# A change to a kernel

A Trainium2 kernel in Tile. Each change is traced through the code before it is run; then its result is given, and at the end why.

## The inputs

From the reference program:

~~~python
kernel_name = 'mk_gnn_ffn_d1_gnn_r8_7ced3d'
~~~

The reference program's inputs, by name, type and shape:

~~~text
x: float32 [12500, 256]
src: int32 [200000]
dst: int32 [200000]
L0_gnn_W1: float32 [256, 256]
L0_gnn_b1: float32 [256]
L0_gnn_W2: float32 [256, 256]
L0_gnn_b2: float32 [256]
L0_gnn_W3: float32 [256, 256]
L0_gnn_b3: float32 [256]
L0_ffn_attention_mask: float32 [8, 1, 1, 512]
L0_ffn_wr: float32 [256, 1]
L0_ffn_br: float32 [1]
L0_ffn_w1: float32 [256, 1024]
L0_ffn_b1: float32 [1024]
L0_ffn_w2: float32 [1024, 256]
L0_ffn_b2: float32 [256]
~~~

## The kernel

This version passes the check below. Parts that the changes do not touch are left out, as marked.

~~~python
import math
from contextlib import ExitStack
import concourse.bass as bass
import concourse.tile as tile
from concourse import mybir
from concourse._compat import with_exitstack
from concourse.bass import ds
F32 = mybir.dt.float32
BF16 = mybir.dt.bfloat16
I32 = mybir.dt.int32
AF = mybir.ActivationFunctionType
OP = mybir.AluOpType
AX = mybir.AxisListType
DVE = mybir.EngineType.DVE
P = 128
N = 12500
D = 256
E = 200000
H = 4 * D
NB = (N + P - 1) // P
TAIL = N - (NB - 1) * P
GT = 4
GE = GT * P
NT = (E + P - 1) // P
NG = (NT + GT - 1) // GT
TC = (NT + P - 1) // P
UG = (E + NB * (GE - 1)) // GE
UT = UG * GT
# ... lines 29 to 33 left out
GP = 8
GQ = (NG + GP - 1) // GP
GC = P // GP
# ... lines 37 to 39 left out
SC = 32
# ... lines 41 to 44 left out
HOT = NP * WB
PASSES = (3, NP, 2)
BUILT = (3, 1, 0)
# ... lines 48 to 50 left out
U = P // 2
CHUNKS = (128, 128, 24, 10, 6, 4) + 10 * (2,)
PAIRED = 5
# ... lines 54 to 65 left out
R = 16
KEPT = 88
YB = 9
PARTS = 3
# ... lines 70 to 89 left out
):
# ... lines 91 to 93 left out
    const = ctx.enter_context(tc.tile_pool(name="const", bufs=1))
    small = ctx.enter_context(tc.tile_pool(name="small", bufs=2))
    dram = ctx.enter_context(tc.tile_pool(name="dram", bufs=1, space=bass.MemoryType.DRAM))
    slots = dram.tile([P * UT, 2], I32, name="slots")
    counts = [dram.tile([NS, P, 2 * WB, HB * U], BF16, name=f"counts{p}") for p in range(NP)]
# ... lines 99 to 103 left out
    iota = const.tile([P, P], F32, name="iota")
    nc.gpsimd.iota(iota, pattern=[[1, P]], base=0, channel_multiplier=0, allow_small_or_imprecise_dtypes=True)
    iota_h = const.tile([P, P], BF16, name="iota_h")
    nc.vector.tensor_copy(iota_h, iota)
    iota_g = const.tile([P, P, GT], BF16, name="iota_g")
    nc.vector.tensor_copy(iota_g, iota[:, :, None].to_broadcast([P, P, GT]))
    col_less = const.tile([P, P], F32, name="col_less")
    nc.gpsimd.iota(col_less, pattern=[[1, P]], base=0, channel_multiplier=-1, allow_small_or_imprecise_dtypes=True)
    pcol = const.tile([P, 1], F32, name="pcol")
    nc.gpsimd.iota(pcol, pattern=[[0, 1]], base=0, channel_multiplier=1, allow_small_or_imprecise_dtypes=True)
    ident = const.tile([P, P], F32, name="ident")
    nc.vector.tensor_scalar(ident, col_less, 0.0, None, op0=OP.is_equal)
    before = const.tile([P, P], F32, name="before")
    nc.vector.tensor_scalar(before, col_less, 0.0, None, op0=OP.is_gt)
    ones = const.tile([P, P], F32, name="ones")
    nc.vector.memset(ones, 1.0)
    eps = const.tile([P, 1], F32, name="eps")
    nc.vector.memset(eps, EPS)
    mean = const.tile([P, NB], F32, name="mean")
    rstd = const.tile([P, NB], F32, name="rstd")
    weight = const.tile([P, NB], F32, name="weight")
    dis = const.tile([P, NB], F32, name="dis")
    of_graph = ExitStack()
    graph = of_graph.enter_context(tc.tile_pool(name="graph", bufs=1))
    idx = graph.tile([P, UT], I32, name="idx")
    lo = graph.tile([P, UT], BF16, name="lo")
    here = graph.tile([P, UG], F32, name="here")
    there = graph.tile([P, UG], F32, name="there")
    block_at = graph.tile([1, UG], I32, name="block_at")
    ring_at = graph.tile([1, NG], I32, name="ring_at")
    cnt = graph.tile([P, NB], F32, name="cnt")
    unruly = graph.tile([1, 1], I32, name="unruly")
    bad = const.tile([P, 9], F32, name="bad")
    nc.vector.memset(bad, 0.0)
    begin = graph.tile([P, HOT], I32, name="begin")
# ... lines 139 to 150 stand in the diff
    nc.vector.tensor_scalar(odd_i, prow, 1, None, op0=OP.bitwise_and)
    odd = graph.tile([P, 1], F32, name="odd")
    nc.vector.tensor_copy(odd, odd_i)
    odd_at = graph.tile([P, 1], F32, name="odd_at")
    nc.vector.tensor_scalar(odd_at, odd, float(NB), None, op0=OP.mult)
    own_half = graph.tile([P, P], F32, name="own_half")
    nc.vector.tensor_scalar(own_half, iota, float(U), None, op0=OP.is_ge)
    nc.vector.tensor_scalar(own_half, own_half, odd, None, op0=OP.is_equal)
    pair = graph.tile([P, U], F32, name="pair")
    half_row = graph.tile([P, 1], F32, name="half_row")
    nc.vector.tensor_tensor(half_row, pcol, odd, OP.subtract)
    nc.vector.tensor_scalar(half_row, half_row, 0.5, None, op0=OP.mult)
    nc.vector.tensor_scalar(pair, iota[:, :U], half_row, None, op0=OP.is_equal)
    layer_w = ((gw1, gb1), (gw2, gb2), (gw3, gb3))
    def layer_product(pool, i):
        wt = pool.tile([P, DC, D], F32, name="gw", bufs=1)
        nc.scalar.dma_start(wt, layer_w[i][0].rearrange("(c p) f -> p c f", p=P))
        return wt
    def on_all(pool, v, n, name):
        t = pool.tile([P, n], F32, name=name, bufs=1)
        nc.scalar.dma_start(t, rows(v, n))
        return t
    def groups():
        b = 0
        while b < NB:
            n = min(GB, NB - b)
            if b + n == NB and TAIL < P and n > 1:
                n -= 1
            yield b, n
            b += n
# ... lines 181 to 216 left out
    def in_lanes(steps):
        lanes = []
        steps = iter(steps)
        while True:
            lanes = [lane for lane in lanes if next(lane, "end") != "end"]
            lane = next(steps, None)
            if lane is not None:
                next(lane)
                lanes.append(lane)
            elif not lanes:
                break
    of_first = ExitStack()
    first_pool = of_first.enter_context(tc.tile_pool(name="first", bufs=2))
    x_all = first_pool.tile([P, NB + 1, D], F32, name="x_all", bufs=1)
    CC = (GQ + GC - 1) // GC
    first_of = first_pool.tile([P, CC], I32, name="first_of", bufs=1)
    nc.vector.memset(first_of, 0)
    with nc.allow_non_contiguous_dma(reason="one target of each group"):
# ... lines 235 to 245 left out
    dt = first_pool.tile([P, TC * P], F32, name="dt", bufs=1)
    sf = first_pool.tile([P, TC, P], F32, name="sf", bufs=1)
    high = first_pool.tile([P, GT, GQ * GP], BF16, name="high", bufs=1)
    digit = first_pool.tile([P, GT, GQ * GP], BF16, name="digit", bufs=1)
    nc.gpsimd.memset(high, -1.0)
# ... lines 251 to 258 left out
    nc.vector.tensor_scalar(own_group, iota[:, :GP], p_f[:, 0:1], None, op0=OP.is_equal)
    own_digit = first_pool.tile([P, 16], F32, name="own_digit", bufs=1)
    nc.vector.tensor_scalar(own_digit, iota[:, :16], p_f[:, 1:2], None, op0=OP.is_equal)
# ... lines 262 to 264 left out
    with ExitStack() as s:
        edges = s.enter_context(tc.tile_pool(name="tiles", bufs=1))
        psum = s.enter_context(tc.tile_pool(name="ps_tiles", bufs=2, space=bass.MemoryType.PSUM))
        nc.gpsimd.memset(lo, -1.0)
        of = []
        full = TC * P if E == TC * P * P else (TC - 1) * P
        for k, (v, fill) in enumerate(((dst, -1), (src, 0))):
            raw = edges.tile([P, TC, P], I32, name=f"raw{k}")
            if full < NT:
                nc.gpsimd.memset(raw[:, TC - 1, :], fill)
            nc.sync.dma_start(raw[:, : full // P, :], v[: full * P].rearrange("(c t e) -> t c e", t=P, e=P))
            more = E // P - full
            if more:
                nc.sync.dma_start(
                    raw[:more, TC - 1, :], v[full * P : (full + more) * P].rearrange("(t e) -> t e", e=P)
                )
            if ER:
                nc.sync.dma_start(
                    raw[more : more + 1, TC - 1, :ER], v[E - ER : E].rearrange("(t e) -> t e", t=1)
                )
            rawf = edges.tile([P, TC, P], F32, name=f"rawf{k}") if k == 0 else sf
            (nc.vector if k == 0 else nc.gpsimd).tensor_copy(rawf, raw)
            of.append(rawf)
        load_x(x_all)
        for c in range(0, TC, 4):
            n = min(4, TC - c)
# ... lines 291 to 296 left out
        di = edges.tile([P, TC * P], I32, name="di")
# ... lines 298 to 300 left out
        hi_i = edges.tile([P, NG * GT], I32, name="hi_i")
        nc.vector.memset(hi_i[:, NT:], -1)
        nc.vector.tensor_scalar(hi_i[:, :NT], li, 3, None, op0=OP.logical_shift_right)
        by_place = lambda t: t.rearrange("p (g j) -> p j g", j=GT)
        nc.vector.tensor_copy(high[:, :, :NG], by_place(hi_i))
        lo_i = edges.tile([P, NG * GT], I32, name="lo_i")
# ... lines 307 to 309 left out
        if ER:
            no = edges.tile([P, 1], F32, name="no")
            nc.vector.tensor_scalar(no, dt[:, NT - 1 : NT], 0.0, float(2 * P), op0=OP.min, op1=OP.mult)
            at = (NT - 1) % GT
            nc.vector.tensor_tensor(
                high[:, at, NG - 1 : NG], high[:, at, NG - 1 : NG], no, OP.add
# ... lines 316 to 326 left out
    for first in range(0, FROM_DVE, 26):
        end = min(first + 26, FROM_DVE)
        of_x.append((first, end, *first_stats(first_pool, x_all, first, end), OP.add))
    def last_stats():
# ... lines 331 to 337 left out
        of_x.append((FROM_DVE, NB, mv[:, :, 0], sd, OP.subtract))
    sq = graph.tile([P, NB], F32, name="sq")
# ... lines 340 to 342 left out
    with ExitStack() as s:
        hot = s.enter_context(tc.tile_pool(name="hot0", bufs=2))
        edges = s.enter_context(tc.tile_pool(name="count", bufs=1))
# ... lines 346 to 348 left out
        nc.vector.tensor_copy(iota_q, iota[:, :16, None].to_broadcast([P, 16, GP]))
# ... lines 350 to 352 left out
        for q0, q1 in ((0, half), (half, GQ)):
            n = q1 - q0
            for j in range(GT):
                of_q = lambda t: t[:, j, q0 * GP : q1 * GP].rearrange("p (q g) -> p q g", g=GP)[:, :, None, :]
                t_h = hot.tile([P, GQ - half, 16, GP], BF16, name="t_h")
                nc.vector.tensor_tensor(
                    t_h[:, :n], of_q(high).to_broadcast([P, n, 16, GP]),
                    iota_q[:, None, :, :].to_broadcast([P, n, 16, GP]), OP.is_equal,
                )
                t_d = hot.tile([P, GQ - half, GP, GP], BF16, name="t_d")
                nc.vector.tensor_tensor(
                    t_d[:, :n], of_q(digit).to_broadcast([P, n, GP, GP]),
                    iota_q[:, None, :GP, :].to_broadcast([P, n, GP, GP]), OP.is_equal,
                )
                for k in range(n):
                    q = q0 + k
                    nc.tensor.matmul(
# ... lines 370 to 372 left out
                        stop=(j == GT - 1 and (q % per_bank == per_bank - 1 or q == GQ - 1)),
# ... lines 374 to 376 left out
        per = edges.tile([P, CC, P], F32, name="per")
# ... lines 378 to 380 left out
        for c in range(CC):
            k0, n = c * GC, min(GC, GQ - c * GC)
            own = hot.tile([P, GC * GP, GP], F32, name="own_c", bufs=1)
            nc.vector.tensor_tensor(
                own[:, : n * GP, :], flat[:, k0 : k0 + n].rearrange("p k d g -> p (k d) g"),
                own_group[:, None, :].to_broadcast([P, n * GP, GP]), OP.mult,
            )
            of_c = hot.tile([P, GC, GP], F32, name="of_c")
            nc.vector.tensor_reduce(
                of_c[:, :n].rearrange("p k d -> p (k d)"), own[:, : n * GP, :], AX.X, OP.add
            )
            wide = hot.tile([P, GC, 16, GP], F32, name="wide")
            nc.vector.tensor_tensor(
                wide[:, :n], of_c[:, :n, None, :].to_broadcast([P, n, 16, GP]),
                own_digit[:, None, :, None].to_broadcast([P, n, 16, GP]), OP.mult,
# ... lines 396 to 401 left out
            nc.vector.tensor_copy(per[:, c, :], p_per[:, c, :])
        low = edges.tile([P, CC], I32, name="low")
        nc.vector.tensor_scalar(low, first_of, P - 1, None, op0=OP.bitwise_and)
        lowf = edges.tile([P, CC], F32, name="lowf")
        nc.vector.tensor_copy(lowf, low)
# ... lines 407 to 412 left out
        for g in range(CC):
            for k, op in ((0, OP.is_ge), (1, OP.is_lt)):
                at = edges.tile([P, NB], F32, name=f"at_b{g}{k}")
                nc.vector.tensor_scalar(at, iota[:, :NB], blkf[:, k, g : g + 1], None, op0=OP.is_equal)
                part = edges.tile([P, P], F32, name=f"part{g}{k}")
                nc.vector.tensor_scalar(part, iota, lowf[:, g : g + 1], None, op0=op)
                parts[g, k] = at, part
        pdeg = pairs_of.rearrange("p m k d g -> p (m k d g)")[:, :NB]
        for g in range(CC):
            for k in range(2):
                at, part = parts[g, k]
                nc.vector.tensor_tensor(part, part, per[:, g, :], OP.mult)
                nc.tensor.matmul(pdeg, part, at, start=(g == 0 and k == 0), stop=(g == CC - 1 and k == 1))
# ... lines 426 to 428 left out
    def group_starts(work, psum):
        p0 = psum.tile([P, NG], F32, name="p0")
        nc.tensor.matmul(p0, ones[0:1, :], dt[0:1, 0 : NG * GT : GT], start=True, stop=True)
# ... lines 432 to 436 left out
        nc.vector.tensor_scalar(block_at[:, :NG], b0, float(NB - 1), float(D), op0=OP.min, op1=OP.mult)
        slot_b = work.tile([1, NG], I32, name="slot_b")
        nc.vector.tensor_scalar(slot_b, b0, R - 1, None, op0=OP.bitwise_and)
        nc.vector.tensor_scalar(ring_at, slot_b, float(D), None, op0=OP.mult)
# ... lines 441 to 446 left out
        nc.vector.tensor_scalar(there[:, :NG], rf, pcol, None, op0=OP.is_gt)
        yield
        for c in range(0, TC, 4):
            n = min(4, TC - c)
# ... lines 451 to 458 left out
        far = work.tile([P, NG, GT], F32, name="far")
        nc.vector.tensor_tensor(
            far, dt[:, : NG * GT].rearrange("p (g t) -> p g t", t=GT),
            p0[:, :, None].to_broadcast([P, NG, GT]), OP.subtract,
# ... lines 463 to 465 left out
        nc.vector.scalar_tensor_tensor(farf, farf, -float(P - 1), farf, op0=OP.add, op1=OP.mult)
        if NT < NG * GT:
# ... lines 468 to 471 left out
        nc.vector.tensor_reduce(bad[:, 0:1], farf, AX.X, OP.max)
# ... lines 473 to 476 left out
        for e in sorted(set(ends)):
            if groups_done(e) < NG:
                nc.vector.memset(least[:, groups_done(e) : groups_done(e) + 1], float(e * P))
        nc.vector.tensor_tensor(least, p0[0:1, :], least, OP.is_lt)
        nc.vector.tensor_reduce(bad[0:1, 8:9], least, AX.X, OP.max)
        yield
        for k, h in enumerate(sorted(set(PASSES))):
            t = first_group(h * WB) * GT
            nc.vector.tensor_scalar(bad[:, 2 + k : 3 + k], dt[:, t - 1 : t], float(h * WB * P), None, op0=OP.is_ge)
        yield
    def sort_edges():
        with ExitStack() as s:
            edges = s.enter_context(tc.tile_pool(name="edges", bufs=1))
            hot = s.enter_context(tc.tile_pool(name="hot", bufs=2))
            work = s.enter_context(tc.tile_pool(name="work", bufs=2))
            slot = edges.tile([P, UT, 2], I32, name="slot")
# ... lines 493 to 514 left out
            if ER:
                sent = edges.tile([P, 1], F32, name="sent")
                nc.vector.tensor_scalar(sent, pcol, float(ER), float(2 * NB), op0=OP.is_ge, op1=OP.mult)
# ... lines 518 to 521 left out
            def one_hot(of, c, n, width, name):
                t = hot.tile([P, HC if name != "rank" else RC, width], BF16, name=f"oh_{name}")
                nc.vector.tensor_tensor(
                    t[:, :n, :],
                    of[:, c : c + n, None].to_broadcast([P, n, width]),
                    iota_h[:, None, :width].to_broadcast([P, n, width]),
                    OP.is_equal,
# ... lines 529 to 531 left out
            with tc.tile_pool(name="ps_deg", bufs=1, space=bass.MemoryType.PSUM) as psum:
# ... lines 533 to 543 left out
                nc.vector.tensor_scalar(n_i[:NB], pn[:NB], float(GE - 1), None, op0=OP.add)
# ... lines 545 to 550 left out
                nc.vector.tensor_scalar(base, pb, float(GE), None, op0=OP.mult)
# ... lines 552 to 556 left out
                nc.gpsimd.iota(past, pattern=[[1, UG]], base=0, channel_multiplier=0, allow_small_or_imprecise_dtypes=True)
# ... lines 558 to 560 left out
                nc.vector.tensor_scalar(block_at, pu, float(NB - 1), float(D), op0=OP.min, op1=OP.mult)
            nc.vector.memset(here, 1.0)
            nc.vector.memset(there, 0.0)
            psum = s.enter_context(tc.tile_pool(name="ps_sort", bufs=2, space=bass.MemoryType.PSUM))
            def rank(c, n, base, pos):
                oh = one_hot(hi, c, n, NB, "rank")
                pr = psum.tile([P, RC + 1, NB], F32, name="pr")
                nc.tensor.matmul(
                    pr[:, : n + 1, :], ones[0:1, :], base[:, None, :].to_broadcast([1, n + 1, NB]), start=True, stop=False
# ... lines 570 to 574 left out
                nc.scalar.copy(nxt, pr[0:1, n, :])
                own = hot.tile([P, RC, NB], F32, name="own")
                nc.vector.tensor_tensor(own[:, :n, :], pr[:, :n, :], oh[:, :n, :], OP.mult)
                nc.vector.tensor_reduce(pos, own[:, :n, :], AX.X, OP.add)
                return nxt
            scattered = []
            def scatter(c, n, pos):
                pi = hot.tile([P, 3, SC], I32, name="pi")
# ... lines 583 to 585 left out
                at = hot.tile([P, SC], I32, name="at")
                nc.vector.scalar_tensor_tensor(
                    at[:, :n], pi[:, 1, :n], float(UT), pi[:, 2, :n], op0=OP.mult, op1=OP.add
                )
                for j in range(n):
                    m = ER if c + j == EC else P
                    st = nc.gpsimd.indirect_dma_start(
                        out=slots,
                        out_offset=bass.IndirectOffsetOnAxis(ap=at[:m, j : j + 1], axis=0),
# ... lines 595 to 599 left out
                    scattered.append(st.ins.name)
            for c in range(0, NCOL, SC):
                n = min(SC, NCOL - c)
                pos = hot.tile([P, SC], F32, name="pos")
# ... lines 604 to 613 left out
    def begins(work, psum):
# ... lines 615 to 618 left out
        pa = psum.tile([P, HOT], F32, name="pa_b")
        nc.tensor.matmul(pa, before, cnt[:, :HOT], start=True, stop=False)
        nc.tensor.matmul(pa, total[:NB].to_broadcast([NB, P]), before[:NB, :HOT], start=False, stop=True)
        yield
        reach = work.tile([P, HOT], F32, name="reach")
        nc.vector.tensor_scalar(reach, pa, float(E - P * len(CHUNKS)), None, op0=OP.is_gt)
        nc.vector.tensor_reduce(bad[:, 4:5], reach, AX.X, OP.max)
        nc.vector.tensor_scalar(begin, pa, float(E - P * len(CHUNKS)), None, op0=OP.min)
        for c in range(1, len(CHUNKS)):
            nc.vector.tensor_scalar(more_at[:, c - 1 : c], begin[:, 0:1], float(c * P), None, op0=OP.add)
        yield
        cap = work.tile([P, HOT], F32, name="cap")
        nc.vector.memset(cap[:, 1:PAIRED], float(P))
        nc.vector.memset(cap[:, PAIRED:], float(U))
        have = work.tile([P, len(CHUNKS)], F32, name="have")
        for c, m in enumerate(CHUNKS):
            nc.vector.memset(have[:, c : c + 1], float(m))
        yield
        nc.vector.tensor_scalar(have, have, pcol, float(P), op0=OP.is_gt, op1=OP.mult)
        nc.vector.tensor_reduce(cap[:, 0:1], have, AX.X, OP.add)
        over = work.tile([P, HOT], F32, name="over")
        nc.vector.tensor_scalar(cap[:, 0:1], cap[:, 0:1], -1.0, None, op0=OP.add)
        nc.vector.tensor_tensor(over, cnt[:, :HOT], cap, OP.is_gt)
        nc.vector.tensor_reduce(bad[:, 5:6], over, AX.X, OP.max)
# ... lines 643 to 650 left out
    def sums_of(i, b, n, work, sums):
# ... lines 652 to 659 left out
        at = b % R if kind == "ring" else b
        nc.vector.tensor_tensor(own[:, :n, :], own[:, :n, :], t[:, at : at + n, :], OP.add)
        if kind == "ring" and at == 0:
# ... lines 663 to 666 left out
    def next_rows(i, b, n, pools, sums):
        work, turn, prod, w = pools
# ... lines 669 to 692 left out
        else:
            nc.scalar.copy(zt[:, :n], pt[:, :n])
# ... lines 695 to 709 left out
        nc.scalar.copy(parts[:, :n, 0, :], own[:, :n, :])
# ... lines 711 to 713 left out
        nc.scalar.copy(parts[:, :n, 1, :], rest[:, :n, :])
# ... lines 715 to 725 left out
    def first_table_beside(w, of):
        with ExitStack() as s:
            pools = (*after_pools(s, 3, 2), {"w": w})
            work = s.enter_context(tc.tile_pool(name="starts", bufs=1))
            psum = s.enter_context(tc.tile_pool(name="ps_starts", bufs=1, space=bass.MemoryType.PSUM))
            def steps():
                for k, (b, n) in enumerate(pairs(0)):
# ... lines 733 to 740 left out
    def last_rows(b, n, pools, sums, ffn_work, kept, kept_rows, ffns):
        work, turn, prod, w = pools
# ... lines 743 to 750 left out
        keep = kept is not None and b >= KEPT
        both = kept.tile([P, n, 2, D], F32, name=f"both{b}") if keep else ffn_work.tile([P, 2, 2, D], F32, name="both", bufs=3)
# ... lines 753 to 784 left out
        zt = kept.tile([P, DC, n, P], F32, name=f"zt{b}") if keep else ffn_work.tile([P, DC, 2, P], F32, name="zt", bufs=3)
        nc.scalar.copy(zt[:, :, :n, :], pt[:, :, :n, :])
        ffns.append((b, n, zt, both, keep))
        if keep:
            kept_rows[b] = n, both
        yield
    def ffn_rows(b, n, zt, both, keep, w, work, prod):
        ht = work.tile([P, HK, 2 * P], F32, name="ht")
        for k0 in range(0, HK, 2):
            ph = prod.tile([P, 2, 2 * P], F32, name="ph3", bufs=2)
            for k in range(k0, k0 + 2):
                for c in range(DC):
                    nc.tensor.matmul(
                        ph[:, k - k0, : n * P], w["1"][:, c, k * P : (k + 1) * P], zt[:, c, :n, :],
                        start=(c == 0), stop=(c == DC - 1),
                    )
                nc.scalar.activation(
                    ht[:, k, : n * P], ph[:, k - k0, : n * P], AF.Gelu_apprx_tanh, bias=w["b1"][:, k : k + 1]
                )
            yield
        py = prod.tile([P, 2, D], F32, name="py", bufs=1)
# ... lines 806 to 815 left out
        if not keep:
# ... lines 817 to 825 left out
    def sum_groups(i, g0, g1, last, to, msg, work, psum, beside=None):
        kind, t = to
        tf = t.rearrange("p b d -> p (b d)")
        for g in range(g0, g1):
            if (g - g0) % VG == 0:
                n = min(VG, g1 - g)
                row, most = (ring_at, R - 1) if kind == "ring" else (block_at, NB - 1)
                _, at = nc.values_load_multi_w_load_instructions(
# ... lines 834 to 836 left out
                    max_val=most * D,
                    skip_runtime_bounds_check_because="never negative, and held to the last block",
                )
            u = g * GT
            tiles = min(GT, last - u)
            m = []
            for j in range(tiles):
                m.append(msg.tile([P, PARTS * D], BF16, name="m"))
                nc.gpsimd.indirect_dma_start(
                    out=m[j],
                    out_offset=None,
                    in_=tables[i],
                    in_offset=bass.IndirectOffsetOnAxis(ap=idx[:, u + j : u + j + 1], axis=0),
                )
            oh = work.tile([P, P, GT], BF16, name="oh")
            nc.vector.tensor_tensor(oh, lo[:, None, u : u + GT].to_broadcast([P, P, GT]), iota_g, OP.is_equal)
            if (g - g0) % 2 == 0:
                pm2 = psum.tile([P, 2, D], F32, name="pm")
            pm = pm2[:, (g - g0) % 2, :]
            for j in range(tiles):
                for k in range(PARTS):
                    nc.tensor.matmul(
                        pm, oh[:, :, j], m[j][:, k * D : (k + 1) * D],
                        start=(j == 0 and k == 0), stop=(j == tiles - 1 and k == PARTS - 1),
                    )
                if beside is not None and j < tiles - 1:
                    beside(g, (g - g0 + (j + 1) / tiles) / (g1 - g0))
            b = at[(g - g0) % VG]
            under_way[0] = g
            for mask, o in ((here, 0), (there, D)):
                sums = tf[:, ds(b + o, D)]
                nc.vector.scalar_tensor_tensor(sums, pm, mask[:, g : g + 1], sums, op0=OP.mult, op1=OP.add)
            under_way[0] = g + 1
# ... lines 870 to 878 stand in the diff
        return [s.enter_context(p) for p in (
            tc.tile_pool(name="rows", bufs=5), tc.tile_pool(name="cols", bufs=2), tc.tile_pool(name="back", bufs=1),
            tc.tile_pool(name="ps_hot", bufs=1, space=bass.MemoryType.PSUM),
        )]
    def build_cost(p):
        cost = 0
        for w in range(p * WB, (p + 1) * WB):
            cost += 2 * (len(CHUNKS) if w == 0 else 1)
            cost += sum(CHUNKS) if w == 0 else P if w < PAIRED else U
        return cost
    def build_counts(p, turn, work, keep, hot, unit, ps_u):
        if True:
            def listed(w, c, m, keys):
                paired = w >= PAIRED
                raw = work.tile([P, P], I32, name="raw_l")
                at = begin[:m, w : w + 1] if c == 0 else more_at[:m, c - 1 : c]
                nc.gpsimd.indirect_dma_start(
                    out=raw[:m, :], out_offset=None, in_=edge_at,
                    in_offset=bass.IndirectOffsetOnAxis(ap=at, axis=1),
                )
                part = work.tile([P, 2, P], I32, name="part_l")
                nc.vector.tensor_scalar(part[:m, 0, :], raw[:m, :], P - 1, None, op0=OP.bitwise_and)
                nc.vector.tensor_scalar(part[:m, 1, :], raw[:m, :], 7, None, op0=OP.logical_shift_right)
                f = work.tile([P, 2, P], F32, name="f_l")
                valid = work.tile([P, P], F32, name="valid_l")
                if paired:
                    for k in range(2):
                        nc.vector.tensor_scalar(
                            valid[:, k * U : (k + 1) * U], iota[:, :U], deg_odd[:, k, w : w + 1], None, op0=OP.is_lt
                        )
                    half = lambda t: t[:, None, :U].to_broadcast([P, 2, U])
                    by = lambda t: t.rearrange("p (k s) -> p k s", k=2)
                    nc.vector.scalar_tensor_tensor(
                        by(f[:, 0, :]), half(part[:, 0, :]), 1.0, by(valid), op0=OP.add, op1=OP.mult
                    )
                    nc.vector.scalar_tensor_tensor(
                        by(f[:, 1, :]), half(part[:, 1, :]), odd_at, by(own_half), op0=OP.add, op1=OP.mult
                    )
                else:
                    limit = work.tile([P, 1], F32, name="limit_l")
                    nc.vector.tensor_scalar(limit, deg_of[:, w : w + 1], -float(c * P), None, op0=OP.add)
                    nc.vector.tensor_scalar(valid, iota, limit, None, op0=OP.is_lt)
                    nc.vector.scalar_tensor_tensor(
                        f[:m, 0, :], part[:m, 0, :], 1.0, valid[:m, :], op0=OP.add, op1=OP.mult
                    )
                    nc.vector.tensor_copy(f[:m, 1, :], part[:m, 1, :])
                pl = turn.tile([P, 2, P], F32, name="pt")
                n = U if paired else m
                by_node = pair if paired else ident
# ... lines 928 to 973 stand in the diff
                        a.rearrange("p (c n) j -> p c (n j)", c=NS),
                    )
    def hot_pass(i, p, turn, dones, rows_p, cols_p, back, ps):
        if True:
            sums = [ps.tile([P, WB * P], F32, name=f"sum{h}") for h in range(2)]
            t_cols = {}
            def load(c):
                if c < NS:
                    t_cols[c] = cols_p.tile([P, 2 * WB, HB, U], BF16, name="t_cols")
                    nc.sync.dma_start(t_cols[c].rearrange("p u n j -> p u (n j)"), counts[p][c])
            load(0)
            for c in range(NS):
                load(c + 1)
                for n in range(HB):
                    t_row = rows_p.tile([P, PARTS * D], BF16, name="t_row")
                    b = c * HB + n
                    nc.sync.dma_start(t_row, tables[i][b * P : (b + 1) * P, :])
                    for h in range(2):
                        for part in range(PARTS):
                            f = part * D + h * P
                            nc.tensor.matmul(
                                sums[h], t_row[:, f : f + P], t_cols[c][:, :, n, :],
                                start=(b == 0 and part == 0), stop=(b == NB - 1 and part == PARTS - 1),
                            )
                        yield 2
            for h in range(2):
                turned = back.tile([P, WB * P], F32, name=f"turned{h}")
                nc.scalar.copy(turned, sums[h])
                sums[h] = turned
                yield 2
            for k in range(0, WB, 2):
                pk = turn.tile([P, 2, DC, P], F32, name="pt")
                for j in range(2):
                    for h in range(2):
                        nc.tensor.transpose(pk[:, j, h, :], sums[h][:, (k + j) * P : (k + j + 1) * P], ident)
                done = dones.tile([P, 2, D], F32, name="done")
                nc.vector.tensor_copy(done.rearrange("p n d -> p (n d)"), pk.rearrange("p n c d -> p (n c d)"))
                yield 2
                yield (p * WB + k, 2, ("whole", done))
    def sorted_check():
        with tc.tile_pool(name="order", bufs=1) as work:
            two = []
            full = (TC - 1) * P
            for k, fill in ((0, -1), (1, N)):
                t = work.tile([P, TC, P], I32, name=f"order{k}")
                nc.vector.memset(t[:, TC - 1, :], fill)
                v = dst[k:E]
                nc.sync.dma_start(t[:, : TC - 1, :], v[: full * P].rearrange("(c t e) -> t c e", t=P, e=P))
                left = E - k - full * P
                m = left // P
                nc.sync.dma_start(
                    t[:m, TC - 1, :], v[full * P : (full + m) * P].rearrange("(t e) -> t e", e=P)
                )
                if left > m * P:
                    nc.sync.dma_start(
# ... lines 1029 to 1035 stand in the diff
            yield 4
    def layer_pools(s, bufs):
        msg = s.enter_context(tc.tile_pool(name="msg", bufs=bufs))
        work = s.enter_context(tc.tile_pool(name="ohs", bufs=5))
        psum = s.enter_context(tc.tile_pool(name="ps_sum", bufs=2, space=bass.MemoryType.PSUM))
        return msg, work, psum
    def after_pools(s, bufs=1, banks=1):
        work = s.enter_context(tc.tile_pool(name="after", bufs=bufs))
        turn = s.enter_context(tc.tile_pool(name="ps_turn", bufs=banks, space=bass.MemoryType.PSUM))
        prod = s.enter_context(tc.tile_pool(name="ps_prod", bufs=banks, space=bass.MemoryType.PSUM))
        return work, turn, prod
    def ffn_pools(s):
        return s.enter_context(tc.tile_pool(name="ffn", bufs=1)), s.enter_context(
            tc.tile_pool(name="ps_ffn", bufs=1, space=bass.MemoryType.PSUM)
        )
    def layer_weights(s, i):
        pool = s.enter_context(tc.tile_pool(name=f"weights{i}", bufs=1))
        w = {"b": on_all(pool, layer_w[i][1], D, "gb")}
        if i < 2:
            w["w"] = layer_product(pool, i + 1)
        else:
            w["r"] = on_all(pool, wr, D, "wrt")
            w["b2"] = on_all(pool, b2, D, "b2t")
            w["1"] = pool.tile([P, DC, H], F32, name="w1t")
            nc.scalar.dma_start(w["1"], w1.rearrange("(c p) h -> p c h", p=P))
            w["2"] = pool.tile([P, HK, D], F32, name="w2t")
            nc.scalar.dma_start(w["2"], w2.rearrange("(c p) d -> p c d", p=P))
            w["b1"] = pool.tile([P, HK], F32, name="b1t")
            nc.scalar.dma_start(w["b1"], b1.rearrange("(c p) -> p c", p=P))
        return w
    def layer(i):
        hot_blocks = PASSES[i] * WB
        g_first = first_group(hot_blocks)
        waiting = [(groups_done(b + n), b, n, ("ring", ring)) for b, n in pairs(hot_blocks)]
        made = BUILT[i]
        before_now = sum(BUILT[:i])
        junk = (hot_blocks - R // 2, R // 2)
        lower[g_first] = max(lower.get(g_first, 0), junk[0])
        with ExitStack() as s:
            w = layer_weights(s, i)
            kept = s.enter_context(tc.tile_pool(name="kept", bufs=1)) if i == 2 else None
            of_ffn = ffn_pools(s) if i == 2 else None
            ffns = []
            ffn = []
            under_ffn = []
            kept_rows = {}
            h = ExitStack()
            dones = (s if i < 2 else h).enter_context(tc.tile_pool(name="dones", bufs=WB))
# ... lines 1084 to 1090 stand in the diff
                passes = list(range(PASSES[i]))
                ready = before_now
                side = sorted_check() if i == 1 else None
                while passes or builds:
                    b = p = None
                    b_cost = p_cost = 0
                    if builds:
                        k, b_cost = builds.pop(0)
                        b = build_counts(k, mine[1], *for_build)
                    if passes and passes[0] < ready:
                        k = passes.pop(0)
                        p_cost = pass_cost
                        p = hot_pass(i, k, mine[1], dones, *for_pass)
                    done_b = done_p = 0
                    while b is not None or p is not None:
                        if p is None or (b is not None and done_b * p_cost <= done_p * b_cost):
                            step = next(b, None)
                            if step is None:
                                b = None
                                ready += 1
                                continue
                            done_b += step
                            yield step
                        else:
                            step = next(p, None)
                            if step is None:
                                p = None
                            elif isinstance(step, tuple):
                                waiting.append((0, *step))
                            else:
                                done_p += step
# ... lines 1122 to 1125 left out
            cost = PASSES[i] * pass_cost + sum(build_cost(before_now + k) for k in range(made)) + (8 if i == 1 else 0)
# ... lines 1127 to 1131 left out
            def after(b, n, sums):
                return next_rows(i, b, n, mine, sums) if i < 2 else last_rows(b, n, mine, sums, of_ffn[0], kept, kept_rows, ffns)
            def go_on(g, most=1):
                for lane in list(lanes):
                    if next(lane, "end") == "end":
                        lanes.remove(lane)
                if len(lanes) < most:
                    ready = next((x for x in waiting if x[0] <= g), None)
                    if ready is not None:
                        waiting.remove(ready)
                        lanes.append(after(*ready[1:]))
                        next(lanes[-1])
            def ffn_on(all_of_them=False):
                if not ffn:
# ... lines 1146 to 1149 left out
                    ffn.append(ffn_rows(*k, w, *of_ffn))
                    under_ffn.append(k)
# ... lines 1152 to 1155 left out
            def beside(g, share):
# ... lines 1157 to 1162 left out
                while done < min(1.0, share / (0.88 if i < 2 else 0.55)) * cost:
                    step = next(it, None)
                    if step is None:
                        break
# ... lines 1167 to 1182 left out
            else:
# ... lines 1184 to 1186 left out
                with ExitStack() as t:
                    left = list(waiting)
                    h.close()
                    mine = (*after_pools(t, 2, 2), w)
                    in_lanes(after(b, n, of) for _, b, n, of in left)
    def ring_check(work):
        bound = work.tile([1, 2, NG], F32, name="bound")
        nc.gpsimd.memset(bound[:, 0, :], float(NB * D))
        nc.gpsimd.memset(bound[:, 1, :], -1.0)
        for g, b in upper.items():
            if b < NB:
                nc.gpsimd.memset(bound[:, 0, g : g + 1], float((b - 1) * D))
        for g, b in lower.items():
            nc.gpsimd.memset(bound[:, 1, g : g + 1], float(b * D))
        for k, op in enumerate((OP.is_gt, OP.is_lt)):
            nc.vector.tensor_tensor(bound[:, k, :], block_at[:, :NG], bound[:, k, :], op)
        nc.vector.tensor_reduce(bad[0:1, 7:8], bound.rearrange("p k g -> p (k g)"), AX.X, OP.max)
    def any_order():
        sort_edges()
        degrees_done()
        with ExitStack() as s:
            whole = s.enter_context(tc.tile_pool(name="whole", bufs=1)).tile([P, NB + 1, D], F32, name="acc")
            load_x(whole)
            with tc.tile_pool(name="first2", bufs=2) as work:
# ... lines 1211 to 1214 left out
            for i in range(3):
                with ExitStack() as t:
# ... lines 1217 to 1219 left out
                        sum_groups(i, 0, UG, UT, ("all", whole), *layer_pools(u, 12))
                    mine = (*after_pools(t, 1 if i == 2 else 2, 1 if i == 2 else 2), w)
                    if i == 2:
                        of_ffn = ffn_pools(t)
                        for b, n in pairs(0):
                            ffns = []
                            for _ in last_rows(b, n, mine, ("all", whole), of_ffn[0], None, None, ffns):
# ... lines 1227 to 1229 left out
                    else:
                        in_lanes(next_rows(i, b, n, mine, ("all", whole)) for b, n in pairs(0))
        choose_and_add(lambda: False, {}, list)
    def choose_and_add(beside, kept_rows, waiting):
        with ExitStack() as s:
            sel = s.enter_context(tc.tile_pool(name="sel", bufs=1))
            psum = s.enter_context(tc.tile_pool(name="ps_sel", bufs=1, space=bass.MemoryType.PSUM))
            work = s.enter_context(tc.tile_pool(name="add", bufs=YB))
# ... lines 1238 to 1246 left out
            in_hbm = list(ahead)
# ... lines 1248 to 1255 left out
            key = sel.tile([P, NB], I32, name="key")
            nc.vector.tensor_tensor(key, bits, sign, OP.bitwise_xor)
            half = sel.tile([P, 2, NB], I32, name="half")
            nc.vector.tensor_scalar(half[:, 0, :], key, 16, None, op0=OP.logical_shift_right)
            nc.vector.tensor_scalar(half[:, 1, :], key, 0xFFFF, None, op0=OP.bitwise_and)
# ... lines 1261 to 1264 left out
            if TAIL < P:
                valid = sel.tile([P, 1], F32, name="valid")
                nc.vector.tensor_scalar(valid, pcol, float(TAIL), None, op0=OP.is_lt)
# ... lines 1268 to 1271 left out
            def count(keys, than, op):
                hit = small.tile([P, NB], F32, name="hit")
                own = small.tile([P, 1], F32, name="own")
                nc.vector.tensor_scalar(hit, keys, than, None, op0=op, op1=OP.add, accum_out=own)
# ... lines 1276 to 1278 left out
            def kth(keys, k, name):
                cur = sel.tile([P, 1], F32, name=f"cur_{name}")
                nc.vector.memset(cur, 0.0)
                for bit in (12, 8, 4, 0):
                    own = small.tile([P, 15], F32, name="own15")
                    to = small.tile([P, 15], F32, name="to")
                    nc.vector.tensor_scalar(to, iota_1f[:, :15], float(1 << bit), cur, op0=OP.mult, op1=OP.add)
                    for j in range(15):
                        hit = small.tile([P, NB], F32, name="hit")
                        nc.vector.tensor_scalar(
                            hit, keys, to[:, j : j + 1], None, op0=OP.is_ge, op1=OP.add, accum_out=own[:, j : j + 1]
# ... lines 1290 to 1297 left out
                    nc.vector.scalar_tensor_tensor(cur, step, float(1 << bit), cur, op0=OP.mult, op1=OP.add)
# ... lines 1299 to 1304 left out
            nc.vector.tensor_scalar(iota_1f, iota[:, :16], 1.0, None, op0=OP.add)
            chi = kth(khi, float(KSEL), "hi")
            k_lo = left(float(KSEL), count(khi, chi, OP.is_gt), "k_lo")
            same = sel.tile([P, NB], F32, name="same")
            nc.vector.tensor_scalar(same, khi, chi, None, op0=OP.is_equal)
# ... lines 1310 to 1312 left out
            k_tie = left(k_lo, count(klo, clo, OP.is_gt), "k_tie")
            tie = sel.tile([P, NB], F32, name="tie")
            nc.vector.tensor_scalar(tie, klo, clo, None, op0=OP.is_equal)
# ... lines 1316 to 1321 left out
            nc.tensor.matmul(prior, n_tie[:NB].to_broadcast([NB, P]), before[:NB, :NB], start=False, stop=True)
# ... lines 1323 to 1325 left out
            for k, c in ((khi, chi), (klo, clo)):
                more = sel.tile([P, NB], F32, name="more")
                nc.vector.tensor_scalar(more, k, c, None, op0=OP.is_gt)
# ... lines 1329 to 1338 left out
            for k, (b, n) in enumerate(in_hbm):
# ... lines 1340 to 1350 left out
    with tc.tile_pool(name="ring", bufs=1) as of_ring:
# ... lines 1352 to 1355 left out
    with tc.tile_pool(name="flag", bufs=1) as work, tc.tile_pool(
        name="ps_flag", bufs=1, space=bass.MemoryType.PSUM
    ) as psum:
        any_bad = work.tile([P, 1], F32, name="any_bad")
        nc.vector.tensor_reduce(any_bad, bad, AX.X, OP.max)
        nc.vector.tensor_scalar(any_bad, any_bad, 0.0, None, op0=OP.is_gt)
# ... lines 1362 to 1374 left out
def kernel(**inputs):
# ... lines 1376 to 1380 left out
    for name in _INS:
# ... lines 1382 to 1385 left out
        args.append(nc.dram_tensor(f"in_{name}_dram", a.shape, mybir.dt.from_np(a.dtype), kind="ExternalInput").ap())
    args.append(nc.dram_tensor("out_0_dram", (N, D), F32, kind="ExternalOutput").ap())
# ... lines 1388 to 1391 left out
~~~

## The check

Each version is built for the chip and then run in the instruction-level simulator with its race detector on. The run must end, and the outputs must be finite and agree with the reference within bounds. A version can fail by a data race, a semaphore race, a deadlock, NaN or inf, wrong values, a read of memory that it has not written, or a refusal by the build. The simulator fills memory that was never written with NaN and refuses most reads of bytes that still belong to an earlier tile. Tile gives a tile its slot at its first write; tiles of one tag take their slots in the order in which the code first writes them, while other ready work may be reordered; a deadlock over slots is found when the kernel is built.

## Change 1, to the kernel above

~~~diff
--- before.py
+++ after.py
@@ -139,12 +139,12 @@
     more_at = graph.tile([P, len(CHUNKS) - 1], I32, name="more_at")
     deg_of = graph.tile([P, HOT], F32, name="deg_of")
     deg_odd = graph.tile([P, 2, HOT], F32, name="deg_odd")
-    iota_1 = graph.tile([P, P], BF16, name="iota_1")
-    nc.vector.tensor_scalar(iota_1, iota, 1.0, None, op0=OP.add)
-    iota_2 = graph.tile([P, 2 * NB], BF16, name="iota_2")
-    by_parity = iota_2.rearrange("p (n k) -> p n k", k=2)
-    nc.vector.tensor_copy(by_parity[:, :, 0], iota[:, :NB])
-    nc.vector.tensor_scalar(by_parity[:, :, 1], iota[:, :NB], float(NB), None, op0=OP.add)
+    iota_1 = graph.tile([P, P, GT], BF16, name="iota_1")
+    nc.vector.tensor_scalar(iota_1, iota[:, :, None].to_broadcast([P, P, GT]), 1.0, None, op0=OP.add)
+    iota_2 = graph.tile([P, 2 * NB, GT], BF16, name="iota_2")
+    by_parity = iota_2.rearrange("p (n k) g -> p n k g", k=2)
+    nc.vector.tensor_copy(by_parity[:, :, 0, :], iota[:, :NB, None].to_broadcast([P, NB, GT]))
+    nc.vector.tensor_scalar(by_parity[:, :, 1, :], by_parity[:, :, 0, :], float(NB), None, op0=OP.add)
     prow = graph.tile([P, 1], I32, name="prow")
     nc.vector.tensor_copy(prow, pcol)
     odd_i = graph.tile([P, 1], I32, name="odd_i")
@@ -870,9 +870,9 @@
             if beside is not None:
                 beside(g + 1, (g + 1 - g0) / (g1 - g0))
     edge_at = bass.AP(tensor=src.tensor, offset=src.offset, ap=[[E, 1], [1, E]])
-    def build_pools(s):
+    def build_pools(s, bufs):
         return [s.enter_context(p) for p in (
-            tc.tile_pool(name="list", bufs=2), tc.tile_pool(name="keys", bufs=2), tc.tile_pool(name="hots", bufs=6),
+            tc.tile_pool(name="list", bufs=2), tc.tile_pool(name="keys", bufs=2), tc.tile_pool(name="hots", bufs=bufs),
             tc.tile_pool(name="unit", bufs=2), tc.tile_pool(name="ps_unit", bufs=2, space=bass.MemoryType.PSUM),
         )]
     def pass_pools(s):
@@ -928,46 +928,59 @@
                 for k in range(2):
                     nc.tensor.matmul(pl[:, k, :n], f[:m, k, :], by_node[:m, :n], start=True, stop=True)
                 nc.vector.tensor_copy(keys, pl[:, :, :n])
+            def one(pa, k, per, hots, start, stop):
+                low, high = hots
+                nc.tensor.matmul(pa[:, :, k * per : (k + 1) * per], low, high, start=start, stop=stop)
             for w in range(p * WB, (p + 1) * WB):
                 paired = w >= PAIRED
                 chunks = CHUNKS if w == 0 else (U if paired else P,)
                 first_col = [sum(chunks[:c]) for c in range(len(chunks))]
-                keys = keep.tile([P, 2, sum(chunks)], F32, name="keys0" if w == 0 else "keys", bufs=1 if w == 0 else 2)
+                keys = keep.tile([P, 2, sum(chunks)], BF16, name="keys0" if w == 0 else "keys", bufs=1 if w == 0 else 2)
                 for c, m in enumerate(chunks):
                     listed(w, c, P if paired else m, keys[:, :, first_col[c] : first_col[c] + m])
                     yield 2
-                width = 2 * NB if paired else NB
+                per = 2 if paired else 1
+                width = per * NB
+                values = iota_2 if paired else iota_g
                 for h in range(2):
                     a = unit.tile([P, NB, U], BF16, name="a")
-                    for j in range(0, U, 4):
-                        pa = ps_u.tile([P, NB, 4], F32, name="pa")
-                        most = 1
-                        for k in range(0, 4, width // NB):
-                            node = h * U + j + k
-                            col = node * NB // width
-                            cs = [c for c, m in enumerate(chunks) if col < m]
-                            most = max(most, len(cs))
-                            for c in cs:
-                                at = first_col[c] + col
-                                low = hot.tile([P, P], BF16, name="low_h")
-                                nc.vector.tensor_scalar(low, iota_1, keys[:, 0, at : at + 1], None, op0=OP.is_equal)
-                                high = hot.tile([P, 2 * NB], BF16, name="high_h")
-                                nc.vector.tensor_scalar(
-                                    high[:, :width], (iota_2 if paired else iota_h)[:, :width],
-                                    keys[:, 1, at : at + 1], None, op0=OP.is_equal,
+                    for j in range(0, U, GT * per):
+                        col = (h * U + j) // per
+                        many = sum(m > col for m in chunks) > 4
+                        places = {}
+                        for k0 in range(0, GT, GT // per):
+                            pa = ps_u.tile([P, NB, 4], F32, name="pa")
+                            for k in range(k0, k0 + GT // per):
+                                if k not in places:
+                                    most = 1 if many else GT
+                                    for c, m in enumerate(chunks):
+                                        n = min(most, m - col - k)
+                                        if n <= 0:
+                                            break
+                                        at = first_col[c] + col + k
+                                        key = lambda q, v: keys[:, q, None, at : at + n].to_broadcast([P, v, n])
+                                        low = hot.tile([P, P, GT], BF16, name="low_h")
+                                        nc.vector.tensor_tensor(low[:, :, :n], key(0, P), iota_1[:, :, :n], OP.is_equal)
+                                        high = hot.tile([P, 2 * NB, GT], BF16, name="high_h")
+                                        nc.vector.tensor_tensor(
+                                            high[:, :width, :n], key(1, width), values[:, :width, :n], OP.is_equal
+                                        )
+                                        for q in range(n):
+                                            places.setdefault(k + q, []).append((low[:, :, q], high[:, :width, q]))
+                                        if many:
+                                            one(pa, k - k0, per, places[k][-1], c == 0, col + k >= max(chunks[c + 1 :], default=0))
+                                        yield 1 if many else 0
+                                if not many:
+                                    for c, hots in enumerate(places[k]):
+                                        one(pa, k - k0, per, hots, c == 0, c == len(places[k]) - 1)
+                                        yield 1
+                            nc.scalar.copy(a[:, :, j + k0 * per : j + k0 * per + 4], pa)
+                            if len(places[k0]) > 2:
+                                top = hot.tile([P, 1], F32, name="top")
+                                nc.vector.tensor_reduce(top, pa.rearrange("p n j -> p (n j)"), AX.X, OP.max)
+                                nc.vector.scalar_tensor_tensor(
+                                    bad[:, 6:7], top, 255.0, bad[:, 6:7], op0=OP.is_gt, op1=OP.max
                                 )
-                                nc.tensor.matmul(
-                                    pa[:, :, k : k + width // NB], low, high[:, :width],
-                                    start=(c == 0), stop=(c == len(cs) - 1),
-                                )
-                                yield 1
-                        nc.scalar.copy(a[:, :, j : j + 4], pa)
-                        if most > 2:
-                            top = hot.tile([P, 1], F32, name="top")
-                            nc.vector.tensor_reduce(top, pa.rearrange("p n j -> p (n j)"), AX.X, OP.max)
-                            nc.vector.scalar_tensor_tensor(
-                                bad[:, 6:7], top, 255.0, bad[:, 6:7], op0=OP.is_gt, op1=OP.max
-                            )
                     nc.vector.tensor_tensor(a[:, w, :], a[:, w, :], ident[:, h * U : (h + 1) * U], OP.add)
                     nc.sync.dma_start(
                         counts[w // WB][:, :, w % WB * 2 + h, :].rearrange("c l x -> l c x"),
@@ -1029,7 +1042,7 @@
                         t[m : m + 1, TC - 1, : left - m * P], v[(full + m) * P : E - k].rearrange("(t e) -> t e", t=1)
                     )
                 two.append(t)
-            down = work.tile([P, TC, P], F32, name="down")
+            down = work.tile([P, TC, P], BF16, name="down")
             nc.vector.tensor_tensor(down, two[0], two[1], OP.is_gt)
             yield 4
             nc.vector.tensor_reduce(bad[:, 1:2], down.rearrange("p c e -> p (c e)"), AX.X, OP.max)
@@ -1084,7 +1097,7 @@
             mine = (*after_pools(h), w)
             pools = layer_pools(h, (30, 30, 20)[i])
             for_pass = pass_pools(h)
-            for_build = build_pools(h) if made else None
+            for_build = build_pools(h, (6, 3)[i]) if made else None
             pass_cost = 4 * NB + 4 + WB
             def all_parts():
                 builds = [(before_now + k, build_cost(before_now + k)) for k in range(made)]
~~~

### Trace

1. The hunks in order.
- Constants: `iota_1` becomes [P, P, GT] bf16 and `iota_2` [P, 2*NB, GT] bf16, both in `graph`.
- `build_pools` takes `bufs` for the pool "hots" (tags `low_h`, `high_h`, `top`).
- `build_counts`: `keys` becomes bf16. One-hots are made up to GT columns at a time by `tensor_tensor`, kept in `places`, and read by matmuls into `pa` (pool "ps_unit", 2 slots).
- `down` becomes bf16.
- `build_pools(h, (6, 3)[i])`.

2. Constants. NB = 98, U = 64, GT = 4. `iota_1` holds 1..128 and `iota_2` at most 97 + 98 = 195, exact in bf16. The second `by_parity` write reads k=0 and writes k=1, which are disjoint elements, both on VectorE under Tile's tracking. `iota_g` is written in `const` at the top, before any build.

3. Are the bf16 keys exact? Row 0 is `(raw & 127) + 1` times valid, at most 128. Row 1 is `raw >> 7`, at most 12499 >> 7 = 97, plus `odd_at` = 98, so at most 195. All are below 256. Column offsets `first_col` are sums of even numbers, and every bf16 start is element-aligned, the rule the Trainium skill gives in "SBUF — State Buffer". `keys` is now a tensor input in SBUF beside a second SBUF input, both from partition 0.

4. Which layer builds what. BUILT = (3, 1, 0): layer 0 builds p = 0, 1, 2 with 6 slots per tag, layer 1 builds p = 3 with 3 slots, and layer 2 has `made` = 0, so `(6, 3)[2]` is never evaluated. Block w = 0, the only one with many chunks, lies in p = 0 and so has 6 slots. WB is left out. w = 3*WB onward has one chunk whether paired or not.

5. Block w = 0, `per` = 1. The k0 loop has one trip, with k = 0..3. CHUNKS = 128, 128, 24, 10, 6, 4, ten of 2.
- col = 0: 16 chunks exceed 0, so `many`. col = 4: 128, 128, 24, 10, 6 gives 5 > 4, `many`. col = 8: 128, 128, 24, 10 gives 4, not `many`. col = 12, 16, 20: 3 chunks. col ≥ 24: 2 chunks.
- With `many`, each pair is consumed at once by `one`. The stop test for k = 0: chunks c..14 have a later maximum ≥ 2 > 0, and c = 15 has default 0, so stop is true there. For k = 2: c = 5 has later maximum 2, 2 ≥ 2 gives stop, and c = 6 has n = 0 and breaks. For col = 4, k = 2 (node 6): c = 3 has later maximum 6, stop; c = 4 has n = 0. These agree with the old `col < m`.

6. Slots when not `many`. At col = 8, k = 0 makes chunks 0, 1, 2 with n = 4 (24 − 8 = 16) and chunk 3 with n = 2. That is four `low_h` and four `high_h` written before any matmul. All k = 0..3 are then in `places`, so nothing more is made. Four live tiles fit 6 slots. The next j's tiles need four: two are free and two wait on matmuls that are earlier in program order and depend only on tiles already written. No cycle forms. At col = 20: 24 − 20 = 4, three tiles. The `break` relies on non-increasing chunks, which holds. In layer 1, one tile per tag per j against 3 slots is enough.

7. Does a later k get an incomplete list? The entries for k+q come from chunks with m > col+k+q. At col = 8, `places[0]` and `places[1]` have 4 entries and `places[2]` and `places[3]` have 3. That matches nodes 8, 9 < 10 and 10, 11 ≥ 10. Only columns `:n` of a tile are written and only q < n are read.

8. PSUM groups. `pa` is 98 × 4 × 4 = 1568 bytes, one bank. Groups run one k after another, each complete before the next start, as `for c, hots in enumerate(places[k])` shows. The Trainium skill, "PSUM — Partial Sum Buffer", says a start clears bits, not data, so finished columns survive. No two groups are open at once in `pa`.

9. Paired blocks, `per` = 2, width 196. j steps by 8, and col = (h*64 + j)/2 runs 0..60, with at+n ≤ 64 = U. k0 is 0 or 2. At k0 = 0, k = 0 makes four columns. k = 0 writes `pa[:, :, 0:2]` and k = 1 writes `2:4`, copied to `a[:, :, j : j+4]`. At k0 = 2 a new `pa` takes k = 2, 3 at k − k0 = 0, 1, copied to j+4..j+8. Key column col+k serves nodes h*64 + j + 2k and +1, as `node * NB // width` did. `iota_2` flat index 2n+k holds n + 98k, the old layout. The last trip j = 56 ends at column 64. Unpaired single-chunk blocks: h = 1, j = 60, col = 124, n = 4, ending at 128.

10. Operand legality. `low[:, :, q]` is a [128, 128] stationary operand with step 4. The kernel already uses `oh[:, :, j]` of this shape, and beyond that the Trainium skill, "TensorE: Matmul & The Clock Gate", allows column steps up to 1,024 elements. The moving operand `high[:, :width, q]` has step 4 and ≤ 196 columns, and it stays within the partition's row. The `key` lambda is used in the same trip, so `at` and `n` are current. `keys[:, q, None, ...]` broadcasts [P, 1, n] to [P, v, n].

11. Pacing. Yields of 0 are not None, so `step is None` does not end a build. Totals: one per matmul in both branches, equal to the old count and to `build_cost`. The `low_h` and `high_h` tiles held across yields are in "hots", which only the build uses. The `top` test `len(places[k0]) > 2` uses the longest list, like the old `most`. `pa` is read by ScalarE and VectorE as before, and Tile serialises one bank.

12. `down`: `is_gt` writes 0 or 1 in bf16, and the max reduce writes fp32 `bad`. It is not a summation, so no low-precision accumulation arises. It shrinks from 13 × 128 × 4 = 6656 to 3328 bytes.

13. Space per partition, before padding.
- Constants: 256 → 1024 and 392 → 1568, +1944 bytes everywhere while `graph` is open.
- Layer 0: hots go, before padding, from 6 × 648 = 3888 to 6 × 2592 = 15552, +11664. `keys0` (320 columns) goes 2560 → 1280 and `keys` 2048 → 1024, −2304. Net +11304.
- Layer 1: 3 × 2592 = 7776, +3888; −1024 for keys, −3328 for `down`, +1944. Net +1480.
- Layer 2: +1944 if `graph` is still open; the line that closes it is left out.
The totals cannot be formed, since several pools are left out.

14. Weighing. No slot cycle, unwritten read, open-group clash or index error appears in the printed lines. The riskiest new use is the four live `low_h`/`high_h` tiles at col = 8, closed by `many = sum(m > col for m in chunks) > 4` against 6 slots in layer 0. The open item is SBUF growth, about 11 KiB in layer 0 and 1.5 to 2 KiB elsewhere, which could bring a build refusal but is not shown to. The version is expected to pass.

Verdict before the run: it passes the check (chance of passing: 72 in 100).

### Result

The version passed the check. It also gave the right result on a Trainium2 chip.

## Why change 1 passed

A near version deadlocked:

~~~text
DeadlockException: Deadlock detected!
Tile t_row_7307 (needed by I-7308, InstDMACopy from kernel.py::997) is waiting for a slot of tag 't_row' (without tag= or offset=, a tile's tag is its name) of pool 'rows' (bufs=5); all of that tag's slots are held by t_row_7128, t_row_7152, t_row_7196, t_row_7234, t_row_7263.
Tile low_h_2953 (needed by I-2954, InstTensorTensor from kernel.py::954) is waiting for a slot of tag 'low_h' (without tag= or offset=, a tile's tag is its name) of pool 'hots' (bufs=8); all of that tag's slots are held by low_h_2921, low_h_2925, low_h_2929, low_h_2933, low_h_2937, low_h_2941, low_h_2945, low_h_2949.
[cut]
~~~

From that version to this one (the hunks that bear on the fault; one other is left out):

~~~diff
--- before.py
+++ after.py
@@ -929,4 +929,7 @@
                     nc.tensor.matmul(pl[:, k, :n], f[:m, k, :], by_node[:m, :n], start=True, stop=True)
                 nc.vector.tensor_copy(keys, pl[:, :, :n])
+            def one(pa, k, per, hots, start, stop):
+                low, high = hots
+                nc.tensor.matmul(pa[:, :, k * per : (k + 1) * per], low, high, start=start, stop=stop)
             for w in range(p * WB, (p + 1) * WB):
                 paired = w >= PAIRED
@@ -944,31 +947,34 @@
                     for j in range(0, U, GT * per):
                         col = (h * U + j) // per
-                        places = []
-                        for c, m in enumerate(chunks):
-                            n = min(GT, m - col)
-                            if n <= 0:
-                                break
-                            at = first_col[c] + col
-                            key = lambda k, v: keys[:, k, None, at : at + n].to_broadcast([P, v, n])
-                            low = hot.tile([P, P, GT], BF16, name="low_h")
-                            nc.vector.tensor_tensor(low[:, :, :n], key(0, P), iota_1[:, :, :n], OP.is_equal)
-                            high = hot.tile([P, 2 * NB, GT], BF16, name="high_h")
-                            nc.vector.tensor_tensor(
-                                high[:, :width, :n], key(1, width), values[:, :width, :n], OP.is_equal
-                            )
-                            places.append((n, low, high))
-                            yield 0
+                        many = sum(m > col for m in chunks) > 4
+                        places = {}
                         for k0 in range(0, GT, GT // per):
                             pa = ps_u.tile([P, NB, 4], F32, name="pa")
                             for k in range(k0, k0 + GT // per):
-                                mine = [(low, high) for n, low, high in places if k < n]
-                                for c, (low, high) in enumerate(mine):
-                                    nc.tensor.matmul(
-                                        pa[:, :, (k - k0) * per : (k - k0 + 1) * per], low[:, :, k], high[:, :width, k],
-                                        start=(c == 0), stop=(c == len(mine) - 1),
-                                    )
-                                    yield 1
+                                if k not in places:
+                                    most = 1 if many else GT
+                                    for c, m in enumerate(chunks):
+                                        n = min(most, m - col - k)
+                                        if n <= 0:
+                                            break
+                                        at = first_col[c] + col + k
+                                        key = lambda q, v: keys[:, q, None, at : at + n].to_broadcast([P, v, n])
+                                        low = hot.tile([P, P, GT], BF16, name="low_h")
+                                        nc.vector.tensor_tensor(low[:, :, :n], key(0, P), iota_1[:, :, :n], OP.is_equal)
+                                        high = hot.tile([P, 2 * NB, GT], BF16, name="high_h")
+                                        nc.vector.tensor_tensor(
+                                            high[:, :width, :n], key(1, width), values[:, :width, :n], OP.is_equal
+                                        )
+                                        for q in range(n):
+                                            places.setdefault(k + q, []).append((low[:, :, q], high[:, :width, q]))
+                                        if many:
+                                            one(pa, k - k0, per, places[k][-1], c == 0, col + k >= max(chunks[c + 1 :], default=0))
+                                        yield 1 if many else 0
+                                if not many:
+                                    for c, hots in enumerate(places[k]):
+                                        one(pa, k - k0, per, hots, c == 0, c == len(places[k]) - 1)
+                                        yield 1
                             nc.scalar.copy(a[:, :, j + k0 * per : j + k0 * per + 4], pa)
-                            if len(places) > 2:
+                            if len(places[k0]) > 2:
                                 top = hot.tile([P, 1], F32, name="top")
                                 nc.vector.tensor_reduce(top, pa.rearrange("p n j -> p (n j)"), AX.X, OP.max)
@@ -1092,5 +1098,5 @@
             pools = layer_pools(h, (30, 30, 20)[i])
             for_pass = pass_pools(h)
-            for_build = build_pools(h, (8, 2)[i]) if made else None
+            for_build = build_pools(h, (6, 3)[i]) if made else None
             pass_cost = 4 * NB + 4 + WB
             def all_parts():
~~~

The riskiest place is the number of `low_h` and `high_h` tiles alive at once in "hots". A tile keeps its slot until its last reader ends. In block w == 0 all 16 entries of `CHUNKS` exceed col = 0. The near version wrote one pair per chunk before any matmul, and the matmul for k = 1 reads the first tile again after the k = 0 group, which needs all 16. With 8 slots the ninth tile waits for a release that depends on itself. The message shows this: `low_h_2953` waits on 'hots' (bufs=8), held by eight `low_h` tiles. The `t_row` wait is likely a consequence further down the queues. The message lists slot waits of Tile's build, so no program came of it.

The line that prevents it is `many = sum(m > col for m in chunks) > 4`. With `many` (col = 0: 16 chunks; col = 4: 5), `most` is 1 and `one` reads each pair once, at once. Otherwise at most four tiles per tag are live (col = 8: 128, 128, 24, 10) against 6 slots. Layer 1 builds single-chunk blocks, one tile per j against 3. The rule, live tiles of a tag within `bufs`, comes from the message; the counts come from the code.

The trace in hindsight. The forecast was right. Steps 5 and 6 decided it: `many` at col = 0 and 4, four live tiles at col = 8 against 6 slots. Two counts are false, neither deciding. Step 6 says the trip after col = 8 needs four tiles; col = 12 has three chunks (128, 128, 24), so two slots are free and one tile waits. Step 13 takes 1024 bytes off `keys` in layer 1; `hot_pass` steps through `WB` by twos, so w ≥ 6 > `PAIRED` there, `keys` has U = 64 columns and goes from 1024 to 512, a net of +1992 and not +1480. Step 10's limit of 1,024 elements is a condition for fast weight load, not a rule of legality. Step 4 rested on `WB`, which is left out, though `p = 3` excludes w == 0 for any positive `WB`. Step 13 could not form totals and did not see where `graph` closes; the pass settles that the SBUF growth (before padding, +11304 bytes in layer 0, +1992 in layer 1) fits. The run on the chip supports step 10 on the step-4 operands for these inputs.

To carry over. When a change makes several tiles of one tag first and reads them later, count the most tiles of that tag alive before the first one's last reader on the worst trip, here the 16-chunk block, and compare with that tag's `bufs`.
